# A change to a kernel

A Trainium2 kernel in raw Bass. Each change is traced through the code before it is run; then its result is given, and at the end why.

## The inputs

From the reference program:

~~~python
kernel_name = 'mk_macaron_d1_jaxref_r8_2f255a'
_drawn_inputs = setup_inputs
def setup_inputs(seed: int=0):
    np.random.seed(seed)
    _w = jnp.asarray
    def _L0_attn_setup():
        import jax, jax.numpy as jnp
        import numpy as np
        D_INNER = 256
        D_STATE = 16
        key = jax.random.key(seed)
        k1, k2 = jax.random.split(key)
        B, L = (4, 256)
        x = jax.random.normal(k1, (B, L, D_INNER), dtype=jnp.float32)
        A_init = jnp.arange(1, D_STATE + 1, dtype=jnp.float32)
        A_log = jnp.log(jnp.broadcast_to(A_init[None, :], (D_INNER, D_STATE)))
        D = jnp.ones((D_INNER,), dtype=jnp.float32)
        fan_in = D_INNER
        bound = 1.0 / np.sqrt(fan_in)
        W_xproj = jax.random.uniform(k2, (D_INNER + 2 * D_STATE, D_INNER), minval=-bound, maxval=bound, dtype=jnp.float32)
        return {'x': x, 'A_log': A_log, 'D': D, 'W_xproj': W_xproj}
    _L0_attn_in = _L0_attn_setup()
    def _L0_ffn_setup():
        import jax, jax.numpy as jnp
        import numpy as np
        E, TOPK, H, I, NSH = (8, 2, 256, 640, 2)
        B, S = (2, 128)
        key = jax.random.key(seed)
        ks = jax.random.split(key, 8)
        sc = 0.02
        return {'x': jax.random.normal(ks[0], (B, S, H), dtype=jnp.float32), 'w_router': jax.random.normal(ks[1], (E, H), dtype=jnp.float32), 'wg': jax.random.normal(ks[2], (E, I, H), dtype=jnp.float32) * sc, 'wu': jax.random.normal(ks[3], (E, I, H), dtype=jnp.float32) * sc, 'wd': jax.random.normal(ks[4], (E, H, I), dtype=jnp.float32) * sc, 'sg': jax.random.normal(ks[5], (NSH, I, H), dtype=jnp.float32) * sc, 'su': jax.random.normal(ks[6], (NSH, I, H), dtype=jnp.float32) * sc, 'sd': jax.random.normal(ks[7], (NSH, H, I), dtype=jnp.float32) * sc}
    _L0_ffn_in = _L0_ffn_setup()
    _d = {'L0_attn_x': _L0_attn_in['x'], 'L0_attn_A_log': _L0_attn_in['A_log'], 'L0_attn_D': _L0_attn_in['D'], 'L0_attn_W_xproj': _L0_attn_in['W_xproj'], 'L0_ffn_w_router': _L0_ffn_in['w_router'], 'L0_ffn_wg': _L0_ffn_in['wg'], 'L0_ffn_wu': _L0_ffn_in['wu'], 'L0_ffn_wd': _L0_ffn_in['wd'], 'L0_ffn_sg': _L0_ffn_in['sg'], 'L0_ffn_su': _L0_ffn_in['su'], 'L0_ffn_sd': _L0_ffn_in['sd']}
    _x0 = _d['L0_attn_x']
    _d['L0_attn_x'] = jax.random.normal(jax.random.fold_in(jax.random.key(seed), 1), (4, 256, 256), dtype=_x0.dtype)
    del _x0
    return _d
def setup_inputs(seed=0):
    import zlib
    import numpy as np
    out = dict(_drawn_inputs(seed))
    spreads = {'L0_attn_D': (1.0, 0.2)}
    factors = {'L0_ffn_w_router': 4.585, 'L0_ffn_wg': 3.966, 'L0_ffn_wu': 3.882, 'L0_ffn_wd': 3.939}
    for name, (base, spread) in spreads.items():
        noise = np.random.default_rng([zlib.crc32(name.encode()), seed]).standard_normal(out[name].shape)
        drawn = base * np.exp(spread * noise) if base else spread * noise
        out[name] = jnp.asarray(drawn.astype(out[name].dtype))
    for name, factor in factors.items():
        out[name] = (out[name] * factor).astype(out[name].dtype)
    return out
~~~

## The kernel

This version passes the check below. Parts that the changes do not touch are left out, as marked.

~~~python
import concourse.bass as bass
from concourse import mybir
from contextlib import ExitStack
P = 128
B, L, H = 4, 256, 256
N = 16
E, I, NSH = 8, 640, 2
HALF = 512
TT = HALF // P
KC = H // P
IC = I // P
GU = 2 * I
NE = E + NSH
XE = H + 2 * N
WHOLE = 5
GROUP = 32
# ... lines 17 to 19 left out
FREE0 = STATIC0 + MT * 3 * GROUP
OWN = [g for tile in MIXED for g in tile]
ROOM = [(P if e < WHOLE else 0) + GROUP * OWN.count(e) for e in range(E)]
GROUPS_MAX = 30
OVER_MAX = GROUPS_MAX - MT
ROWS = -(-(FREE0 + GROUPS_MAX * GROUP + P - GROUP) // P) * P
CLEARED = ROWS // P
# ... lines 27 to 33 stand in the diff
SHARED = [[("shared", E + k, t) for t in range(TT)] for k in range(NSH)]
ROUTED = [("whole", e, e) for e in range(WHOLE)] + [("mixed", None, m) for m in range(MT)]
ORDERS = [SHARED[0] + SHARED[1][:2] + ROUTED + SHARED[1][2:],
# ... lines 37 to 39 left out
SEGS = len(ORDERS)
SEG_TILES = len(ORDERS[0])
TILES = SEGS * SEG_TILES
# ... lines 43 to 69 left out
def half_states(first, n, part):
    a = PER_TILE * (n - first) - 1
    a, b = (a, a + 2) if part == 0 else (a + 2, a + PER_TILE)
    if n == first:
        a, b = (0, 0) if part == 0 else (0, 2)
    return range(a, b)
def slot_loads(h, m):
    return h * len(range(m % SLOTS, N, SLOTS)) + m // SLOTS + 1
HALVES = KC * N
PER_TILE = 3
SLOTS = 3
S1, S2, S3 = SEG_TILES, 2 * SEG_TILES, 3 * SEG_TILES
# ... lines 82 to 97 stand in the diff
]
def last_ahead_of_overflow(s):
    last = None
    for step in SCHEDULE:
        if step[0] in ("tiles", "scan"):
            last = step[2] - 1
        elif step[0] == "second":
            last = step[1]
        elif step == ("O", s):
            return last
NORM = {key: k for k, key in enumerate(x[1:] for x in SCHEDULE if x[0] == "N1")}
def build(nc, x_in, alog_in, d_in, wx_in, wr_in, wg_in, wu_in, wd_in, sg_in, su_in, sd_in,
          ident_in, upper_in, keys_in, slots_in, plan_in, out):
    fp32 = mybir.dt.float32
    i32 = mybir.dt.int32
# ... lines 113 to 115 left out
    xg_dram = [nc.dram_tensor(f"xg_rows{s}", [TT * P + ROWS, H], fp32, kind="Internal").ap() for s in range(2)]
    yg_dram = [nc.dram_tensor(f"yg_rows{s}", [ROWS, H], fp32, kind="Internal").ap() for s in range(2)]
    bc_dram = nc.dram_tensor("bc_rows", [2, 2 * N, HALF], fp32, kind="Internal").ap()
    ctx = ExitStack()
    with ctx:
        def sb(name, shape, dt=fp32):
            return ctx.enter_context(nc.sbuf_tensor(name, shape, dt))
        def sem(name):
            return ctx.enter_context(nc.semaphore(name))
        w_gu = sb("w_gu", [P, NE * KC * GU])
        w_dn = sb("w_dn", [P, NE * IC * H])
# ... lines 127 to 133 stand in the diff
        dpar = sb("dpar", [P, KC])
        aneg = sb("aneg", [P, KC * N])
        keys = sb("keys", [P, TT, E])
# ... lines 137 to 143 stand in the diff
        xt = sb("xt", [P, 2, KC, P])
        hb = sb("hb", [P, 2, I])
        ob = sb("ob", [P, 2, H])
# ... lines 147 to 152 left out
        xn = {"P": region[:, 0:1024].rearrange("p (t h) -> p t h", t=TT),
              "A": region[:, 1024:2048].rearrange("p (t h) -> p t h", t=TT)}
        bx = region[:, 1024:2048].rearrange("p (d t) -> p d t", d=KC)
        dt = region[:, 2048:3072].rearrange("p (d t) -> p d t", d=KC)
        dtx = region[:, 3072:4096].rearrange("p (d t) -> p d t", d=KC)
        xnt = sb("xnt", [P, KC, HALF])
# ... lines 159 to 164 stand in the diff
        st = sb("st", [P, TT, 6])
        mv = sb("mv", [P, TT, 2])
# ... lines 167 to 170 left out
        ex = sb("ex", [P, TT, E])
# ... lines 172 to 181 left out
        tf = sb("tf", [P, GROUPS_MAX])
# ... lines 183 to 188 left out
        ps = ctx.enter_context(nc.psum_tensor("ps", [P, 8 * 512], fp32))
# ... lines 190 to 193 left out
        bank6 = ps[:, 6 * 512:7 * 512]
        bank7 = ps[:, 7 * 512:8 * 512]
# ... lines 196 to 209 left out
        s_rows = [sem(f"s_rows{s}") for s in range(SEGS)]
# ... lines 211 to 220 left out
        s_xnt = sem("s_xnt")
        s_lg = sem("s_lg")
        s_neg = sem("s_neg")
        s_ex = sem("s_ex")
# ... lines 225 to 228 left out
        s_sc = [sem(f"s_sc{s}") for s in range(SEGS)]
# ... lines 230 to 236 left out
        s_bcs = sem("s_bcs")
        s_bcd = [sem(f"s_bcd{k}") for k in range(2)]
        s_boot = sem("s_boot")
        s_bcl = [sem(f"s_bcl{k}") for k in range(SLOTS)]
# ... lines 241 to 244 left out
        s_hc = sem("s_hc")
        s_acc = sem("s_acc")
# ... lines 247 to 253 stand in the diff
        s_h = sem("s_h")
        s_tr6 = sem("s_tr6")
# ... lines 256 to 263 left out
        s_odone = sem("s_odone")
        over_sems = ("oxg", "otr", "oxt", "ogu", "otanh", "oa", "oh", "ohp", "oht", "odn", "oev", "oy")
# ... lines 266 to 273 stand in the diff
        block = ctx.enter_context(nc.Block())
        @block.sync
        def _(sp):
            sp.dma_start(xres[:, 0:TT, :], x_in[0:HALF, :].rearrange("(t p) h -> p t h", p=P)).then_inc(s_xin, 16)
            for dst, src in ((ident[:, :], ident_in), (wr[:, :, :], wr_in), (keys[:, :, :], keys_in),
# ... lines 279 to 283 left out
            sp.dma_start(xg_dram[0][TT * P:TT * P + CLEARED * P, :].rearrange("(p a) h -> p a h", p=P),
                         zeros.rearrange("p (a h) -> p a h", a=1).to_broadcast([P, CLEARED, H])
                         ).then_inc(s_clr[0], 16)
            for dst, src in ((aneg[:, :], alog_in), (dpar[:, :], d_in), (wx[:, :, :], wx_in)):
# ... lines 288 to 292 left out
            def load_rows(n):
                q, m, rows = n % 2, index_of(n), xg_dram[segment(n) % 2]
                if kind_of(n) == "mixed":
                    a, b = TT * P + FREE0 + m * GROUP, TT * P + STATIC0 + m * 3 * GROUP
                    sp.dma_start(xg[0:GROUP, q, :], rows[a:a + GROUP, :]).then_inc(s_xg[q], 16)
                    sp.dma_start(xg[GROUP:P, q, :], rows[b:b + 3 * GROUP, :]).then_inc(s_xg[q], 16)
# ... lines 299 to 301 left out
            def store_rows(n):
# ... lines 303 to 306 left out
                if kind_of(n) == "mixed":
                    a, b = FREE0 + m * GROUP, STATIC0 + m * 3 * GROUP
                    sp.dma_start(rows[a:a + GROUP, :], ob[0:GROUP, q, :]).then_inc(s_y[q], 16)
                    sp.dma_start(rows[b:b + 3 * GROUP, :], ob[GROUP:P, q, :]).then_inc(s_y[q], 16)
                else:
                    sp.dma_start(rows[m * P:(m + 1) * P, :], ob[:, q, :]).then_inc(s_y[q], 16)
            def fetch_rows(m):
# ... lines 314 to 316 left out
                if m == first_shared_load(s):
                    sp.wait_ge(s_rows[s], 16)
                if m == first_routed(s):
                    sp.wait_ge(s_sc[s], N_SC)
# ... lines 321 to 323 left out
            def body(n):
                near = n + 4 < TILES and segment(n + 4) == segment(n)
                if near:
                    fetch_rows(n + 4)
                if routed(n):
                    store_rows(n)
                if not near:
                    fetch_rows(n + 4)
            def load_bc(h, m):
                sp.dma_start(bcs[m % SLOTS], bc_dram[h].rearrange("(c m) t -> m c t", c=2)[m:m + 1]
                             .to_broadcast([P, 2, HALF])).then_inc(s_bcl[m % SLOTS], 16)
            def states(first, n, part, h):
                for g in half_states(first, n, part):
                    m = g // KC + SLOTS
                    if g % KC == KC - 1 and m < N:
                        sp.wait_ge(s_hc, HALVES * h + g + 1)
                        load_bc(h, m)
            for step in SCHEDULE:
                kind = step[0]
                if kind == "start":
                    for e in EARLY:
                        load_weights(e)
                elif kind == "tiles":
                    for n in range(step[1], step[2]):
                        body(n)
                elif kind == "second":
                    body(step[1])
                elif kind == "scan":
                    first, last, h = step[1:]
                    sp.wait_ge(s_bcd[h], 16)
# ... lines 354 to 362 stand in the diff
                        body(n)
                        states(first, n, 1, h)
                elif kind == "O":
# ... lines 366 to 368 left out
                    sp.wait_ge(s_sc[s], N_SC)
# ... lines 370 to 372 left out
                    more = sp.value_load(limit[0:1, s:s + 1], min_val=0, max_val=OVER_MAX)
                    with sp.If(more > 0):
                        with sp.Fori(0, OVER_MAX) as i:
                            with sp.If(more > i):
                                sp.dma_start(xg_o, xg_dram[s % 2][bass.ds(i * GROUP + (TT * P + FREE0 + MT * GROUP), P), :]
# ... lines 378 to 388 left out
                elif kind == "C" and step[1] == 3 and step[3] == TT:
                    sp.wait_ge(s_comb, 4 * TT)
                    sp.wait_ge(s_ev, TILES - 1)
                    sp.dma_start(out[HALF:-P, :].rearrange("(t p) h -> p t h", p=P),
                                 xres[:, TT:2 * TT - 1, :]).then_inc(s_fin, 16)
            sp.wait_ge(s_ev, TILES)
# ... lines 395 to 397 left out
        def _(pe):
            held = []
            def banks_free():
                for semaphore, value in held:
# ... lines 402 to 404 left out
            def gate_up_fixed(n, c0, c1):
                p, e, t = n % 2, expert_of(n), index_of(n)
                for c in range(c0, c1):
                    for k in range(KC):
                        x = xt[:, p, k, :] if loaded(n) else xnt[:, k, t * P:(t + 1) * P]
                        last = nc.tensor.matmul(gup(p)[:, c * P:(c + 1) * P], w_gu4[:, e, k, c * P:(c + 1) * P], x,
                                                start=(k == 0), stop=(k == KC - 1))
                return last
            def gate_up_mixed(n, free, c0, c1):
                p = n % 2
                for a in range(c0, c1, 512):
                    b = min(a + 512, c1)
                    for k in range(KC):
                        for j in range(4):
# ... lines 419 to 423 left out
                            last = nc.tensor.matmul(gup(p)[r:r + GROUP, a:b], xt[:, p, k, r:r + GROUP], w,
                                                    start=(k == 0), stop=(k == KC - 1))
                return last
            def gate_up(n, free, c0, c1):
                return gate_up_mixed(n, free, c0 * P, c1 * P) if kind_of(n) == "mixed" else gate_up_fixed(n, c0, c1)
# ... lines 429 to 434 left out
            def down_mixed(n, free):
                p = n % 2
                for c in range(IC):
                    for j in range(4):
                        r = j * GROUP
                        if j == 0:
                            w = w_dn[:, bass.ds(free * (IC * H) + c * H, H)]
                        else:
                            w = w_dn4[:, MIXED[index_of(n)][j - 1], c, :]
                        ins = nc.tensor.matmul(outp(p)[r:r + GROUP, :], hb[:, p, c * P + r:c * P + r + GROUP], w,
                                               start=(c == 0), stop=(c == IC - 1))
                return ins
            def turn_rows(rows, dst):
                for k in range(KC):
                    last = nc.tensor.transpose(dst[:, k * P:(k + 1) * P], rows[:, k * P:(k + 1) * P], ident[:, :])
                return last
            def turn_hidden(h, dst):
                for c in range(IC):
# ... lines 453 to 459 stand in the diff
                if kind_of(n) == "mixed":
# ... lines 461 to 465 left out
            free = {}
            def rows_of(n):
                if n + 2 < TILES and loaded(n + 2):
                    pe.wait_ge(s_xg[n % 2], 16 * moves(n + 2, n % 2, loaded))
                    turn_rows(xg[:, n % 2, :], rows_turned(n % 2)).then_inc(s_tr, 1)
            def rest_of_gate_up(n):
                if n < TILES:
# ... lines 473 to 479 stand in the diff
                    first_use(n + 1, 1)
# ... lines 481 to 491 stand in the diff
                if kind_of(n) == "mixed":
                    pe.wait_ge(s_ht, mixed_upto(n))
                    down_mixed(n, free[n]).then_inc(s_dn, 1)
                else:
                    pe.wait_ge(s_h, n + 1)
                    rows_of(n)
                    down_fixed(n).then_inc(s_dn, 1)
            def body(n):
                first(n)
                second(n)
            def overflow(s):
# ... lines 503 to 505 left out
                more = pe.value_load(limit[0:1, s:s + 1], min_val=0, max_val=OVER_MAX)
# ... lines 507 to 540 left out
            for _ in range(FILL):
                nc.tensor.matmul(gup(0)[:, 0:H], ones[:, :], zeros, start=True, stop=True)
            pe.wait_ge(s_cst, 16 * N_CST)
            for step in SCHEDULE:
                kind = step[0]
                if kind == "T":
                    k = NORM[step[1:]]
                    banks_free()
                    for t in range(TT):
                        pe.wait_ge(s_xn, TT * k + t + 1)
                        for d in range(KC):
                            at = (t // 2 * 4 + d * 2 + t % 2) * P
                            last = nc.tensor.transpose(both_banks[:, at:at + P],
                                                       xn[step[1]][:, t, d * P:(d + 1) * P], ident[:, :])
                        if t % 2 == 1:
                            last.then_inc(s_xnp, 1)
# ... lines 557 to 570 stand in the diff
                    banks_free()
                    flat = both[:, :, :].rearrange("p t e -> p (t e)")
                    nc.tensor.matmul(bank7[:, 0:TT * E], upper[:, :], flat, start=True, stop=True)
                    nc.tensor.matmul(bank7[:, TT * E:2 * TT * E], ones[:, :], flat, start=True,
                                     stop=True).then_inc(s_rk, 1)
                    held[:] = [(s_rkc, s + 1)]
# ... lines 577 to 591 stand in the diff
                            pe.wait_ge(s_bcs, h + 1)
                        for d in range(KC):
                            last = nc.tensor.matmul(both_banks[:, o * HALF:(o + 1) * HALF],
                                                    wx[:, d, o * P:(o + 1) * P], xnt[:, d, :],
                                                    start=(d == 0), stop=(d == KC - 1))
                        last.then_inc(s_dtr, 1)
                    held[:] = [(s_dt, KC * (h + 1))]
                elif kind == "Y":
# ... lines 600 to 602 left out
                    for t in range(TT):
                        for d in range(KC):
                            last = nc.tensor.transpose(both_banks[:, (t * KC + d) * P:(t * KC + d + 1) * P],
                                                       xnt[:, d, t * P:(t + 1) * P], ident[:, :])
                        if t % 2 == 1:
                            last.then_inc(s_yt, 1)
                    held[:] = [(s_yadd, h + 1)]
                elif kind in ("tiles", "scan"):
                    for n in range(step[1], step[2]):
# ... lines 612 to 617 stand in the diff
                    overflow(step[1])
        @block.scalar
        def _(act):
# ... lines 621 to 625 left out
            def tanh(n):
                p = n % 2
                act.wait_ge(s_gate, n + 1)
                nc.scalar.activation(hb[:, p, :], gup(p)[:, 0:I], ACT.Tanh, scale=0.5).then_inc(s_tanh, 1)
            def first(n):
                q = n % 2
                if kind_of(n) == "mixed":
                    act.wait_ge(s_tr6, mixed_upto(n))
                    if n + 2 < TILES:
                        act.wait_ge(s_tr, turned(n + 2))
                    nc.scalar.activation(hb[:, q, :], hidden_turned(q), ACT.Copy).then_inc(s_ht, 1)
                if n + 1 < TILES:
                    if n > 0:
                        act.wait_ge(s_dn, n)
                    tanh(n + 1)
            def second(n):
                q = n % 2
                if n + 2 < TILES and loaded(n + 2):
                    act.wait_ge(s_tr, turned(n + 2))
                    nc.scalar.activation(xt[:, q, :, :].rearrange("p k m -> p (k m)"), rows_turned(q),
                                         ACT.Copy).then_inc(s_xtc, 1)
                if routed(n):
                    act.wait_ge(s_dn, n + 1)
                    before = moves(n - 1, q, routed)
                    if before:
                        act.wait_ge(s_y[q], 16 * before)
                    nc.scalar.activation(ob[:, q, :], outp(q), ACT.Copy).then_inc(s_ev, 1)
            def clear(dst, count, done):
                act.dma_start(dst.rearrange("(p a) h -> p a h", p=P),
                              zeros.rearrange("p (a h) -> p a h", a=1).to_broadcast([P, count, H])).then_inc(done, 16)
            def body(n):
                first(n)
                second(n)
                for e in LATE.get(n, ()):
                    for k, (dst, src) in enumerate(weights_of(e)):
                        act.dma_start(dst, src).then_inc(s_w[e][k], 16)
                if n == 9:
                    act.wait_ge(s_zero, 1)
                    clear(xg_dram[1][TT * P:TT * P + CLEARED * P, :], CLEARED, s_clr[1])
                if n == 10:
                    for k in range(2):
                        clear(yg_dram[k][OVER_ROW:, :], OVER_CLEARED, s_clr[2])
            def overflow(s):
                o = s_o[s]
                q = last_ahead_of_overflow(s) % 2
                act.wait_ge(s_pos, s + 1)
                more = act.value_load(limit[0:1, s:s + 1], min_val=0, max_val=OVER_MAX)
# ... lines 673 to 696 left out
            def states(first, n, part, h):
                for g in half_states(first, n, part):
                    m, d = g // KC, g % KC
                    if g == KC:
                        act.wait_ge(s_dtx, KC * (h + 1))
                        for k in range(KC):
                            ins = nc.scalar.activation(xnt[:, k, :], xnt[:, k, :], ACT.Copy, scale=dpar[:, k:k + 1])
# ... lines 704 to 707 left out
                        act.wait_ge(s_hc, HALVES * h + g - KC + 1)
                    bank = state_banks[:, d, :].rearrange("p (b t) -> p b t", b=2)
# ... lines 710 to 715 stand in the diff
                if kind == "T":
                    for b in range(2):
                        act.wait_ge(s_xnp, 2 * NORM[step[1:]] + b + 1)
# ... lines 719 to 739 stand in the diff
                    for n in range(step[1], step[2]):
                        body(n)
                elif kind == "scan":
                    start, last, h = step[1:]
                    for n in range(start, last):
                        states(start, n, 0, h)
# ... lines 746 to 751 stand in the diff
                elif kind == "O":
                    overflow(step[1])
        @block.gpsimd
        def _(pool):
            nc.gpsimd.memset(mhalf[:, :], -0.5).then_inc(s_ones, 1)
            pool.wait_ge(s_ones, 2)
            for step in SCHEDULE:
                kind = step[0]
                if kind == "N1":
                    pool.wait_ge(s_var, NORM[step[1:]] + 1)
                    nc.gpsimd.tensor_tensor(rs[:, :], ve[:, :], mhalf[:, :], ALU.pow).then_inc(s_pow, 1)
                elif kind == "N2":
                    if step[1] == "P" and first_shared_load(step[2]) is not None:
                        s = step[2]
                        pool.wait_ge(s_xn, TT * (NORM["P", s] + 1))
                        if s >= 2:
                            pool.wait_ge(s_tr, turned((s - 1) * SEG_TILES - 1))
                        pool.dma_start(xg_dram[s % 2][0:HALF, :].rearrange("(t p) h -> p t h", p=P),
                                       xn["P"]).then_inc(s_rows[s], 16)
                elif kind == "S":
                    s, part = step[1:]
                    if part == 1:
                        pool.wait_ge(s_sc[s], N_SC // 2)
# ... lines 775 to 780 left out
                    for t in range(part * (TT // 2), (part + 1) * (TT // 2)):
                        for j in range(2):
                            nc.gpsimd.indirect_dma_start(
                                out=xg_dram[s % 2],
                                out_offset=bass.IndirectOffsetOnAxis(ap=pos[:, s, j, t:t + 1], axis=0),
                                in_=xn["P"][:, t, :], in_offset=None).then_inc(s_sc[s], 16)
                elif kind == "G":
# ... lines 788 to 791 left out
                    if s == 2:
                        pool.wait_ge(s_sc[3], N_SC)
# ... lines 794 to 797 left out
                    for t in range(TT):
                        for j in range(2):
                            nc.gpsimd.indirect_dma_start(
                                out=gat[:, t, j, :], out_offset=None, in_=yg_dram[s % 2],
                                in_offset=bass.IndirectOffsetOnAxis(ap=ypos[:, s, j, t:t + 1], axis=0)
                                ).then_inc(s_gat[t], 16)
                        if t == TT // 2 - 1:
                            for u in range(TT // 2):
                                pool.wait_ge(s_gat[u], 2 * 16 * (s + 1))
# ... lines 807 to 813 stand in the diff
                        m, d = g // KC, g % KC
                        pool.wait_ge(s_bcl[m % SLOTS], 16 * slot_loads(h, m))
                        if m > 0:
                            pool.wait_ge(s_scan, HALVES * h + g - KC + 1)
                        nc.gpsimd.tensor_tensor(bx[:, d, :], dtx[:, d, :], bcs[m % SLOTS][:, 0, :],
                                                ALU.mult).then_inc(s_bx, 1)
# ... lines 820 to 822 left out
                    for g in range(HALVES):
# ... lines 824 to 830 left out
                        nc.gpsimd.tensor_tensor(xnt[:, d, :], xnt[:, d, :], hh[:, d, :], ALU.add).then_inc(s_acc, 1)
        @block.vector
        def _(dve):
# ... lines 834 to 842 left out
            def hidden(n):
# ... lines 844 to 846 left out
                nc.vector.scalar_tensor_tensor(out=h, in0=h, scalar=1.0, in1=gup(p)[:, 0:I],
                                               op0=ALU.add, op1=ALU.mult).then_inc(s_a, 1)
                dve.wait_ge(s_a, n + 1)
                dve.wait_ge(s_up, n + 1)
                nc.vector.tensor_tensor(h, h, gup(p)[:, I:GU], ALU.mult).then_inc(s_h, 1)
            def first(n):
                if n + 1 < TILES:
                    hidden(n + 1)
            def second(n):
                q = n % 2
                if not routed(n):
                    x = xres[:, segment(n) % 2 * TT + index_of(n), :]
                    dve.wait_ge(s_dn, n + 1)
                    nc.vector.scalar_tensor_tensor(out=x, in0=outp(q), scalar=0.25, in1=x,
                                                   op0=ALU.mult, op1=ALU.add).then_inc(s_ev, 1)
            def body(n):
                first(n)
                second(n)
            def overflow(s):
# ... lines 866 to 868 left out
                with dve.If(more > 0):
                    with dve.Fori(0, OVER_MAX) as i:
                        with dve.If(more > i):
                            dve.wait_ge(o["otanh"], i + 1)
                            nc.vector.scalar_tensor_tensor(out=hb_o, in0=hb_o, scalar=1.0, in1=gup(q)[:, 0:I],
                                                           op0=ALU.add, op1=ALU.mult).then_inc(o["oa"], 1)
                            dve.wait_ge(o["oa"], i + 1)
                            nc.vector.tensor_tensor(hb_o, hb_o, gup(q)[:, I:GU], ALU.mult).then_inc(o["oh"], 1)
# ... lines 877 to 881 left out
            def states(those, h):
                for g in those:
# ... lines 884 to 886 left out
                    nc.vector.tensor_tensor_scan(state_banks[:, d, :], state_banks[:, d, :], bx[:, d, :], 0.0,
                                                 ALU.mult, ALU.add).then_inc(s_scan, 1)
# ... lines 889 to 891 left out
                    nc.vector.tensor_tensor(hh[:, d, :], state_banks[:, d, :], bcs[m % SLOTS][:, 1, :],
                                            ALU.mult).then_inc(s_hc, 1)
# ... lines 894 to 903 left out
            def norm(k, kind, half):
                src = xres[:, half * TT:(half + 1) * TT, :]
                dve.wait_ge(s_pow, k + 1)
                link(nc.vector.tensor_tensor(rt[:, :], rs[:, :], rs[:, :], ALU.mult))
                link(nc.vector.tensor_tensor(rt[:, :], rt[:, :], ve[:, :], ALU.mult))
                link(nc.vector.tensor_scalar(rt[:, :], rt[:, :], -0.5, 1.5, ALU.mult, ALU.add))
                link(nc.vector.tensor_tensor(rt[:, :], rt[:, :], rs[:, :], ALU.mult))
                if kind == "P" and half == 1 and k == NORM["P", 1]:
                    dve.wait_ge(s_rows[0], 16)
                    dve.wait_ge(s_sc[0], N_SC)
# ... lines 914 to 924 stand in the diff
                for top, one in ((m1, one1), (m2, one2)):
                    link(nc.vector.tensor_reduce(top[:, :], sc[:, :, :], AX.X, ALU.max))
                    link(nc.vector.tensor_tensor(eq[:, :, :], sc[:, :, :], over_e(top[:, :]), ALU.is_equal))
                    link(nc.vector.tensor_tensor(eq[:, :, :], eq[:, :, :], keys[:, :, :], ALU.mult))
                    link(nc.vector.tensor_reduce(kk[:, :], eq[:, :, :], AX.X, ALU.max))
                    link(nc.vector.tensor_tensor(one[:, :, :], keys[:, :, :], over_e(kk[:, :]), ALU.is_equal))
                    if one is one1:
                        link(nc.vector.scalar_tensor_tensor(out=sc[:, :, :], in0=one[:, :, :], scalar=-2.0,
                                                            in1=sc[:, :, :], op0=ALU.mult, op1=ALU.add))
                nc.vector.tensor_tensor(both[:, :, :], one1[:, :, :], one2[:, :, :], ALU.add).then_inc(s_oh, 1)
                link(nc.vector.tensor_tensor(kk[:, :], m1[:, :], m2[:, :], ALU.add))
                link(nc.vector.reciprocal(kk[:, :], kk[:, :]))
                link(nc.vector.tensor_scalar(kk[:, :], kk[:, :], 0.25, None, ALU.mult))
                nc.vector.tensor_tensor(wgt[:, s, 0, :], m1[:, :], kk[:, :], ALU.mult)
                link(nc.vector.tensor_tensor(wgt[:, s, 1, :], m2[:, :], kk[:, :], ALU.mult))
            def route_rows(s):
                dve.wait_ge(s_rk, s + 1)
                nc.vector.tensor_copy(eq[:, :, :].rearrange("p t e -> p (t e)"), bank7[:, 0:TT * E])
                nc.vector.tensor_copy(tot[:, :, :].rearrange("p t e -> p (t e)"),
                                      bank7[:, TT * E:2 * TT * E]).then_inc(s_rkc, 1)
# ... lines 945 to 958 left out
                nc.vector.scalar_tensor_tensor(out=sc[:, :, :], in0=eq[:, :, :], scalar=P - 0.5,
                                               in1=over_t(step_on), op0=ALU.is_gt, op1=ALU.mult)
                link(nc.vector.tensor_tensor(both[:, :, :], eq[:, :, :], over_t(room), ALU.is_ge))
                link(nc.vector.tensor_tensor(both[:, :, :], both[:, :, :], over_t(ebase[:, :]), ALU.mult))
# ... lines 963 to 965 left out
                nc.vector.tensor_tensor(one1[:, :, :], one1[:, :, :], eq[:, :, :], ALU.mult)
                link(nc.vector.tensor_tensor(one2[:, :, :], one2[:, :, :], eq[:, :, :], ALU.mult))
# ... lines 968 to 973 left out
                link(nc.vector.tensor_tensor(
                    over, slots[:, :].rearrange("p (j a) -> p j a", a=1).to_broadcast([P, GROUPS_MAX, E]),
# ... lines 976 to 982 stand in the diff
                for t in range(t0, t1):
                    dve.wait_ge(s_gat[t], 2 * 16 * (s + 1))
                    for j in range(2):
                        ins = nc.vector.scalar_tensor_tensor(out=x[:, t, :], in0=gat[:, t, j, :],
                                                             scalar=wgt[:, s, j, t:t + 1], in1=x[:, t, :],
                                                             op0=ALU.mult, op1=ALU.add)
# ... lines 989 to 1006 left out
            for step in SCHEDULE:
                kind = step[0]
                if kind == "N1":
                    if step[1:] == ("P", 1):
                        dve.wait_ge(s_xin2, 16)
                    if step[1] == "A":
                        dve.wait_ge(s_ev, (step[2] + 1) * SEG_TILES)
                    variance(NORM[step[1:]], step[1], step[2] % 2)
# ... lines 1015 to 1021 stand in the diff
                        dve.wait_ge(s_alog, 1)
# ... lines 1023 to 1028 stand in the diff
                    combine(*step[1:])
# ... lines 1030 to 1036 stand in the diff
                                                       in1=dt[:, d, :], op0=ALU.max, op1=ALU.add).then_inc(s_dt, 1)
                        dve.wait_ge(s_dt, KC * h + d + 1)
                        dve.wait_ge(s_xnt, 2 * (NORM["A", h] + 1))
                        nc.vector.tensor_tensor(dtx[:, d, :], dt[:, d, :], xnt[:, d, :], ALU.mult).then_inc(s_dtx, 1)
# ... lines 1041 to 1048 left out
                elif kind == "tiles":
                    for n in range(step[1], step[2]):
                        body(n)
                    done = step[2]
                elif kind == "scan":
                    start, last, h = step[1:]
                    for n in range(start, last):
# ... lines 1056 to 1059 left out
                        body(n)
                        states(behind, h)
# ... lines 1062 to 1067 stand in the diff
                elif kind == "O":
                    overflow(step[1])
def kernel(L0_attn_x, L0_attn_A_log, L0_attn_D, L0_attn_W_xproj, L0_ffn_w_router, L0_ffn_wg, L0_ffn_wu,
           L0_ffn_wd, L0_ffn_sg, L0_ffn_su, L0_ffn_sd):
    import numpy as np
    import concourse.bacc as bacc
    from concourse.bass_utils import run_bass_kernel_spmd
    def split_in(w):
        w = np.swapaxes(np.asarray(w), -1, -2)
        w = w.reshape(w.shape[:-2] + (w.shape[-2] // P, P, w.shape[-1]))
        return np.swapaxes(w, -3, -2)
    expert_key = np.broadcast_to(np.arange(E, 0, -1, dtype=np.float32), (P, TT, E))
    slot = np.broadcast_to(np.arange(GROUPS_MAX, dtype=np.float32), (P, GROUPS_MAX))
    room_groups = [r // GROUP for r in ROOM]
    plan = np.concatenate([np.asarray(v, np.float32).ravel() for v in (ROOM, BASE, STEP, OVER, room_groups)])
    plan = np.broadcast_to(plan, (P, plan.size))
    ins = {
# ... lines 1085 to 1091 stand in the diff
        "upper": np.triu(np.ones((P, P), np.float32), 1),
        "keys": expert_key, "slots": slot, "plan": plan,
    }
    ins = {k: np.ascontiguousarray(v) for k, v in ins.items()}
    nc = bacc.Bacc("TRN2", target_bir_lowering=False, num_devices=1)
    args = [nc.dram_tensor("in_" + k, v.shape, mybir.dt.from_np(v.dtype), kind="ExternalInput").ap() for k, v in ins.items()]
    out = nc.dram_tensor("out", (B * L, H), mybir.dt.float32, kind="ExternalOutput").ap()
    build(nc, *args, out)
    got = run_bass_kernel_spmd(nc, [{"in_" + k: v for k, v in ins.items()}], core_ids=[0])
    return np.asarray(got.results[0]["out"]).reshape(B, L, H)
~~~

## The check

Each version is built for the chip and then run in the instruction-level simulator with its race detector on. The run must end, and the outputs must be finite and agree with the reference within bounds. A version can fail by a data race, a semaphore race, a deadlock, NaN or inf, wrong values, a read of memory that it has not written, or a refusal by the build. The simulator fills memory that was never written with NaN and refuses most reads of bytes that still belong to an earlier tile. The race detector takes semaphore waits and drains, with what follows from them, as order. Queue order serves between TensorE's matmuls and transposes, except in the row-tile case below; on another engine it does not order a compute instruction's write after an earlier compute instruction's read, whatever the distance. It also counts as data races, when nothing orders them, two engines on one PSUM bank and 32-partition quadrant, reads included; two matmuls from different row tiles of one tiling mode into one bank and quadrant; and two Pool instructions in which different Q7 cores both read or both write the same 16 partitions, the cores being counted from each operand's start partition. A wait on an engine's compute instruction covers its earlier compute instructions. Most reads of SBUF or PSUM bytes last written under another tensor's name are refused, padding included.

## Change 1, to the kernel above

~~~diff
--- before.py
+++ after.py
@@ -27,7 +27,7 @@
 OVER_ROW = FREE0 + MT * GROUP
 OVER_CLEARED = (ROWS - OVER_ROW) // P
 STEPS = 16
-FILL = 15
+FILL = 12
 BASE = [P * e if e < WHOLE else STATIC0 + GROUP * OWN.index(e) for e in range(E)]
 STEP = [STATIC0 + GROUP * OWN.index(e) - P - P * e if e < WHOLE and e in OWN else 0 for e in range(E)]
 OVER = [FREE0 - ROOM[e] - BASE[e] - STEP[e] for e in range(E)]
@@ -82,16 +82,16 @@
 SCHEDULE = [
     ("N1", "P", 0), ("N2", "P", 0), ("T", "P", 0), ("R1", 0), ("start",), ("R2", 0), ("S", 0, 0), ("S", 0, 1),
     ("tiles", 0, 6), ("N1", "P", 1), ("N2", "P", 1), ("tiles", 6, 8), ("T", "P", 1), ("tiles", 8, 9), ("R1", 1),
-    ("tiles", 9, 10), ("R2", 1), ("S", 1, 0), ("S", 1, 1), ("tiles", 10, S1 - 2), ("O", 0), ("G", 0),
+    ("scored", 9, 1), ("second", 9), ("R2", 1), ("S", 1, 0), ("S", 1, 1), ("tiles", 10, S1 - 2), ("O", 0), ("G", 0),
     ("tiles", S1 - 2, S1 - 1), ("C", 0, 0, 2), ("tiles", S1 - 1, S1), ("C", 0, 2, 3), ("first", S1), ("C", 0, 3, TT),
     ("N1", "A", 0), ("second", S1), ("N2", "A", 0), ("first", S1 + 1), ("T", "A", 0), ("second", S1 + 1), ("X1", 0),
     ("scan", S1 + 2, S1 + 13, 0), ("first", S1 + 13), ("Y", 0), ("N1", "P", 2), ("N2", "P", 2), ("second", S1 + 13),
     ("O", 1), ("G", 1), ("first", S1 + 14), ("T", "P", 2), ("second", S1 + 14), ("R1", 2),
-    ("tiles", S1 + 15, S1 + 16), ("R2", 2), ("S", 2, 0), ("tiles", S2 - 1, S2), ("C", 1, 0, TT), ("N1", "A", 1),
+    ("scored", S1 + 15, 2), ("second", S1 + 15), ("R2", 2), ("S", 2, 0), ("tiles", S2 - 1, S2), ("C", 1, 0, TT), ("N1", "A", 1),
     ("S", 2, 1), ("tiles", S2, S2 + 1), ("N2", "A", 1), ("first", S2 + 1), ("T", "A", 1), ("second", S2 + 1), ("X1", 1),
     ("scan", S2 + 2, S2 + 13, 1), ("first", S2 + 13), ("Y", 1), ("N1", "P", 3), ("N2", "P", 3), ("second", S2 + 13),
     ("first", S2 + 14), ("T", "P", 3), ("second", S2 + 14), ("O", 2), ("R1", 3),
-    ("tiles", S2 + 15, S2 + 16), ("R2", 3), ("S", 3, 0), ("S", 3, 1), ("G", 2),
+    ("scored", S2 + 15, 3), ("second", S2 + 15), ("R2", 3), ("S", 3, 0), ("S", 3, 1), ("G", 2),
     ("tiles", S2 + 16, S3 + 6), ("C", 2, 0, TT), ("tiles", S3 + 6, S3 + 13), ("O", 3), ("G", 3),
     ("tiles", S3 + 13, TILES - 2), ("C", 3, 0, 2), ("first", TILES - 2), ("C", 3, 2, TT), ("second", TILES - 2),
     ("tiles", TILES - 1, TILES),
@@ -127,7 +127,7 @@
         w_gu4 = w_gu[:, :].rearrange("p (e k i) -> p e k i", e=NE, k=KC)
         w_dn4 = w_dn[:, :].rearrange("p (e c h) -> p e c h", e=NE, c=IC)
         wx = sb("wx", [P, KC, XE])
-        wr = sb("wr", [P, KC, E])
+        wr = sb("wr", [P, KC, GROUP])
         ident = sb("ident", [P, P])
         upper = sb("upper", [P, P])
         ones = sb("ones", [P, P])
@@ -137,7 +137,7 @@
         slots = sb("slots", [P, GROUPS_MAX])
         plan = sb("plan", [P, 5 * E])
         room, base, step_on, over_on, room_groups = (plan[:, k * E:(k + 1) * E] for k in range(5))
-        table = sb("table", [1, SEGS * GROUPS_MAX], i32)
+        table = sb("table", [1, 2 * GROUPS_MAX], i32)
         limit = sb("limit", [1, SEGS], i32)
         xres = sb("xres", [P, 2 * TT, H])
         xg = sb("xg", [P, 2, H])
@@ -159,6 +159,7 @@
         hh = sb("hh", [P, KC, HALF])
         bcb = sb("bcb", [P, 2, 2, HALF])
         bcs = [bcb[:, 0, :, :], bcb[:, 1, :, :], region[:, 0:1024].rearrange("p (c t) -> p c t", c=2)]
+        turned_logits = hh[:, 1, 0:P]
         zeros = bcb[:, 0, 0, 0:H]
         over = hh[:, 0, 0:GROUPS_MAX * E].rearrange("p (j e) -> p j e", e=E)
         needs = hh[:, 0, GROUPS_MAX * E:(GROUPS_MAX + STEPS) * E].rearrange("p (e c) -> p e c", c=STEPS)
@@ -247,7 +248,7 @@
         s_yt = sem("s_yt")
         s_yadd = sem("s_yadd")
         s_xg = [sem(f"s_xg{k}") for k in range(2)]
-        s_xt0c = sem("s_xt0c")
+        s_lgc = sem("s_lgc")
         s_gate = sem("s_gate")
         s_up = sem("s_up")
         s_tanh = sem("s_tanh")
@@ -266,8 +267,8 @@
         s_o = [{name: sem(f"s_{name}{s}") for name in over_sems} for s in range(SEGS)]
         N_CST = 6
         N_SC = 2 * TT * 16
-        EARLY = (E + 1, 0, 1)
-        LATE = {3: (2,), 4: (3, 4), 5: (5,), 6: (6,), 7: (7,)}
+        EARLY = (E + 1, 0)
+        LATE = {3: (1, 2), 4: (3, 4), 5: (5,), 6: (6,), 7: (7,)}
         def weights_of(e):
             g, u, d, k = (wg_in, wu_in, wd_in, e) if e < E else (sg_in, su_in, sd_in, e - E)
             return ((w_gu4[:, e, :, 0:I], g[k]), (w_gu4[:, e, :, I:GU], u[k]), (w_dn4[:, e, :, :], d[k]))
@@ -354,9 +355,10 @@
                     for s in range(2):
                         sp.wait_ge(s_clr[s], 16)
                     sp.wait_ge(s_clr[2], 32)
-                    sp.wait_ge(s_rows[1 + h], 16)
-                    sp.wait_ge(s_sc[1 + h], N_SC)
                     for m in range(SLOTS):
+                        if m == SLOTS - 1:
+                            sp.wait_ge(s_rows[1 + h], 16)
+                            sp.wait_ge(s_sc[1 + h], N_SC)
                         load_bc(h, m)
                     for n in range(first, last):
                         states(first, n, 0, h)
@@ -453,7 +455,7 @@
                     ins = nc.tensor.transpose(dst[:, c * P:(c + 1) * P], h[:, c * P:(c + 1) * P], ident[:, :])
                 return ins
             def free_expert(s, group):
-                return pe.value_load(table[0:1, bass.ds(s * GROUPS_MAX + group, 1)], min_val=0, max_val=E - 1)
+                return pe.value_load(table[0:1, bass.ds(s % 2 * GROUPS_MAX + group, 1)], min_val=0, max_val=E - 1)
             def first_use(n, k):
                 if n >= SEG_TILES:
                     return
@@ -473,7 +475,11 @@
                     if n > 1:
                         pe.wait_ge(s_ev, n - 1)
                     gate_up(n, free[n], 8, 2 * IC).then_inc(s_up, 1)
-            def first(n):
+            def turn_logits(s):
+                pe.wait_ge(s_lgc, s + 1)
+                nc.tensor.transpose(bank6[:, P:2 * P], turned_logits, ident[:, :]).then_inc(s_lg, 1)
+                held[:] = [(s_neg, s + 1)]
+            def first(n, router=None):
                 q = n % 2
                 if n + 1 < TILES:
                     first_use(n + 1, 0)
@@ -481,11 +487,15 @@
                     if loaded(n + 1):
                         pe.wait_ge(s_xtc, turned(n + 1))
                     free[n + 1] = free_expert(segment(n + 1), index_of(n + 1)) if kind_of(n + 1) == "mixed" else None
-                    gate_up(n + 1, free[n + 1], 0, 8).then_inc(s_gate, 1)
+                    gate_up(n + 1, free[n + 1], 0, 4)
+                if router is not None:
+                    turn_logits(router)
                 if kind_of(n) == "mixed":
                     pe.wait_ge(s_h, n + 1)
                     turn_hidden(hb[:, q, :], hidden_turned(q)).then_inc(s_tr6, 1)
                     rows_of(n)
+                if n + 1 < TILES:
+                    gate_up(n + 1, free[n + 1], 4, 8).then_inc(s_gate, 1)
                 rest_of_gate_up(n + 1)
             def second(n):
                 first_use(n, 2)
@@ -557,14 +567,13 @@
                     held[:] = [(s_xnt, 2 * (k + 1))]
                 elif kind == "R1":
                     s = step[1]
-                    for t in range(TT):
-                        if t % 2 == 0:
-                            pe.wait_ge(s_xnt, 2 * NORM["P", s] + t // 2 + 1)
-                        for d in range(KC):
-                            last = nc.tensor.matmul(bank6[:, t * E:(t + 1) * E], xnt[:, d, t * P:(t + 1) * P],
-                                                    wr[:, d, :], start=(d == 0), stop=(d == KC - 1))
+                    pe.wait_ge(s_xnt, 2 * (NORM["P", s] + 1))
+                    for d in range(KC):
+                        for t in range(TT):
+                            last = nc.tensor.matmul(bank6[t * GROUP:(t + 1) * GROUP, 0:P], wr[:, d, :],
+                                                    xnt[:, d, t * P:(t + 1) * P], start=(d == 0), stop=(d == KC - 1))
                     last.then_inc(s_lg, 1)
-                    held[:] = [(s_neg, s + 1)]
+                    held[:] = []
                 elif kind == "R2":
                     s = step[1]
                     pe.wait_ge(s_oh, s + 1)
@@ -577,15 +586,18 @@
                 elif kind == "start":
                     weights_in(E, 0)
                     weights_in(E, 1)
-                    gate_up(0, None, 0, 8).then_inc(s_gate, 1)
+                    gate_up(0, None, 0, 4)
+                    turn_logits(0)
+                    gate_up(0, None, 4, 8).then_inc(s_gate, 1)
                     gate_up(0, None, 8, 2 * IC).then_inc(s_up, 1)
                 elif kind == "X1":
                     h = step[1]
                     pe.wait_ge(s_xnt, 2 * (NORM["A", h] + 1))
                     banks_free()
                     for d in range(KC):
-                        last = nc.tensor.matmul(bank7[0:2 * N, :], wx[:, d, H:XE], xnt[:, d, :],
-                                                start=(d == 0), stop=(d == KC - 1))
+                        for t in range(TT):
+                            last = nc.tensor.matmul(bank7[t * 2 * N:(t + 1) * 2 * N, 0:P], wx[:, d, H:XE],
+                                                    xnt[:, d, t * P:(t + 1) * P], start=(d == 0), stop=(d == KC - 1))
                     last.then_inc(s_bcp, 1)
                     for o in range(KC):
                         if o == KC - 1:
@@ -612,6 +624,8 @@
                         body(n)
                 elif kind == "first":
                     first(step[1])
+                elif kind == "scored":
+                    first(step[1], step[2])
                 elif kind == "second":
                     second(step[1])
                 elif kind == "O":
@@ -710,6 +724,9 @@
                     nc.scalar.activation(bank[:, :, 0:1], pre[:, 0, 0:2].rearrange("p (b t) -> p b t", t=1), ACT.Copy)
                     nc.scalar.activation(bank[:, :, 1:L], dt[:, d, :].rearrange("p (b t) -> p b t", b=2)[:, :, 1:L],
                                          ACT.Exp, scale=aneg[:, d * N + m:d * N + m + 1]).then_inc(s_ab, 1)
+            def exponentials(s):
+                act.wait_ge(s_neg, s + 1)
+                nc.scalar.activation(ex[:, :, :], ex[:, :, :], ACT.Exp).then_inc(s_ex, 1)
             nc.scalar.preload_act_table_set("exp_and_others")
             for step in SCHEDULE:
                 kind = step[0]
@@ -719,21 +736,19 @@
                         ins = nc.scalar.activation(xnt[:, :, b * 2 * P:(b + 1) * 2 * P],
                                                    state_banks[:, b, :].rearrange("p (d t) -> p d t", d=KC), ACT.Copy)
                         ins.then_inc(s_xnt, 1)
-                elif kind == "R1":
-                    act.wait_ge(s_neg, step[1] + 1)
-                    nc.scalar.activation(ex[:, :, :], ex[:, :, :], ACT.Exp).then_inc(s_ex, 1)
                 elif kind == "start":
+                    exponentials(0)
                     tanh(0)
                 elif kind == "R2" and step[1] == 1:
                     act.wait_ge(s_par, 48)
                     nc.scalar.activation(aneg[:, :], aneg[:, :], ACT.Exp).then_inc(s_alog, 1)
                 elif kind == "X1":
                     h = step[1]
+                    nc.scalar.preload_act_table_set("natural_log_exp_and_others")
                     for d in range(KC):
                         act.wait_ge(s_dtr, KC * h + d + 1)
                         link(nc.scalar.activation(dt[:, d, :], state_banks[:, d, :], ACT.Abs))
                         link(nc.scalar.activation(dt[:, d, :], dt[:, d, :], ACT.Exp, scale=-1.0))
-                    for d in range(KC):
                         nc.scalar.activation(dt[:, d, :], dt[:, d, :], ACT.Ln, bias=1.0).then_inc(s_lnp, 1)
                     nc.scalar.preload_act_table_set("exp_and_others")
                 elif kind == "tiles":
@@ -746,6 +761,9 @@
                         body(n)
                         states(start, n, 1, h)
                 elif kind == "first":
+                    first(step[1])
+                elif kind == "scored":
+                    exponentials(step[2])
                     first(step[1])
                 elif kind == "second":
                     second(step[1])
@@ -807,7 +825,8 @@
                 elif kind == "X1":
                     h = step[1]
                     pool.wait_ge(s_bcs, h + 1)
-                    pool.dma_start(bc_dram[h], hh[0:2 * N, 0, :]).then_inc(s_bcd[h], 16)
+                    pool.dma_start(bc_dram[h].rearrange("n (t l) -> t n l", t=TT),
+                                   hh[:, 0, 0:P]).then_inc(s_bcd[h], 16)
                 elif kind == "scan":
                     h = step[3]
                     def input_of(g):
@@ -914,11 +933,14 @@
                 for t in range(TT):
                     nc.vector.tensor_scalar(xn[kind][:, t, :], src[:, t, :], mv[:, t, 0:1], rt[:, t:t + 1],
                                                   ALU.subtract, ALU.mult).then_inc(s_xn, 1)
+            def copy_logits(s):
+                dve.wait_ge(s_lg, 2 * s + 1)
+                nc.vector.tensor_copy(turned_logits, bank6[:, 0:P]).then_inc(s_lgc, 1)
             def route_scores(s):
                 dve.wait_ge(s_cst, 16 * N_CST)
-                dve.wait_ge(s_lg, s + 1)
-                nc.vector.tensor_scalar(ex[:, :, :].rearrange("p t e -> p (t e)"), bank6[:, 0:TT * E], -1.0, 88.0,
-                                        ALU.mult, ALU.min).then_inc(s_neg, 1)
+                dve.wait_ge(s_lg, 2 * s + 2)
+                logits = bank6[:, P:2 * P].rearrange("p (t e) -> p t e", t=TT)
+                nc.vector.tensor_scalar(ex[:, :, :], logits[:, :, 0:E], -1.0, 88.0, ALU.mult, ALU.min).then_inc(s_neg, 1)
                 dve.wait_ge(s_ex, s + 1)
                 link(nc.vector.tensor_scalar(sc[:, :, :], ex[:, :, :], 1.0, None, ALU.add))
                 link(nc.vector.reciprocal(sc[:, :, :], sc[:, :, :]))
@@ -976,7 +998,7 @@
                     over_t(cum[:, :], GROUPS_MAX), ALU.is_ge))
                 link(nc.vector.tensor_reduce(tf[:, :], over, AX.X, ALU.add))
                 nc.vector.tensor_scalar(limit[0:1, s:s + 1], cum[0:1, E - 1:E], float(-MT), 0.0, ALU.add, ALU.max)
-                nc.vector.tensor_scalar(table[0:1, s * GROUPS_MAX:(s + 1) * GROUPS_MAX], tf[0:1, :],
+                nc.vector.tensor_scalar(table[0:1, s % 2 * GROUPS_MAX:(s % 2 + 1) * GROUPS_MAX], tf[0:1, :],
                                         float(E - 1), None, ALU.min).then_inc(s_pos, 1)
             def combine(s, t0, t1):
                 x = xres[:, s % 2 * TT:(s % 2 + 1) * TT, :]
@@ -1015,7 +1037,7 @@
                 elif kind == "N2":
                     norm(NORM[step[1:]], step[1], step[2] % 2)
                 elif kind == "R1":
-                    route_scores(step[1])
+                    copy_logits(step[1])
                 elif kind == "R2":
                     route_rows(step[1])
                     if step[1] == 1:
@@ -1023,6 +1045,7 @@
                         nc.vector.tensor_scalar(aneg[:, :], aneg[:, :], -1.0, None, ALU.mult).then_inc(s_aneg, 1)
                         dve.wait_ge(s_aneg, 1)
                 elif kind == "start":
+                    route_scores(0)
                     hidden(0)
                 elif kind == "C":
                     dve.wait_ge(s_ev, done)
@@ -1030,7 +1053,7 @@
                 elif kind == "X1":
                     h = step[1]
                     dve.wait_ge(s_bcp, h + 1)
-                    nc.vector.tensor_copy(hh[0:2 * N, 0, :], bank7[0:2 * N, :]).then_inc(s_bcs, 1)
+                    nc.vector.tensor_copy(hh[:, 0, 0:P], bank7[:, 0:P]).then_inc(s_bcs, 1)
                     for d in range(KC):
                         dve.wait_ge(s_lnp, KC * h + d + 1)
                         nc.vector.scalar_tensor_tensor(out=dt[:, d, :], in0=state_banks[:, d, :], scalar=0.0,
@@ -1062,6 +1085,9 @@
                     done = last
                 elif kind == "first":
                     first(step[1])
+                elif kind == "scored":
+                    route_scores(step[2])
+                    first(step[1])
                 elif kind == "second":
                     second(step[1])
                     done = step[1] + 1
@@ -1085,7 +1111,7 @@
         "x": np.asarray(L0_attn_x).reshape(B * L, H),
         "alog": np.swapaxes(np.asarray(L0_attn_A_log).reshape(KC, P, N), 0, 1).reshape(P, KC * N),
         "d": np.asarray(L0_attn_D).reshape(KC, P).T,
-        "wx": split_in(L0_attn_W_xproj), "wr": split_in(L0_ffn_w_router),
+        "wx": split_in(L0_attn_W_xproj), "wr": np.pad(split_in(L0_ffn_w_router), ((0, 0), (0, 0), (0, GROUP - E))),
         "wg": split_in(L0_ffn_wg), "wu": split_in(L0_ffn_wu), "wd": split_in(L0_ffn_wd),
         "sg": split_in(L0_ffn_sg), "su": split_in(L0_ffn_su), "sd": split_in(L0_ffn_sd),
         "ident": np.eye(P, dtype=np.float32),
~~~

### Trace

1. Hunks in order.
- FILL 15→12.
- SCHEDULE: tiles 9, S1+15 and S2+15 become ("scored", n, s) plus ("second", n).
- wr becomes [P, KC, 32].
- table has two halves, indexed by s % 2.
- turned_logits = hh[:,1,0:128].
- s_xt0c is renamed s_lgc.
- EARLY/LATE: expert 1 moves to ACT's tile 3.
- SP scan: the s_rows/s_sc waits move to before slot 2's load.
- PE: turn_logits, and the gate split 0-4 / 4-8.
- R1 writes bank6 by quadrants; X1 writes bank7 by quadrants.
- ACT: exponentials, the Ln loop merged, one table preload, a "scored" branch.
- Pool: bc_dram store through a rearranged view.
- DVE: copy_logits, a new route_scores, "scored", the X1 copy.
- Host: wr is padded.

2. Router matmul. `bank6[t*GROUP:(t+1)*GROUP, 0:P]` with lhsT `wr[:, d, :]` (128x32) and rhs 128x128 gives a 32x128 output. For t=0..3 the quadrants are 0, 32, 64, 96. Does interleaving four open groups break accumulation? The Trainium skill's PSUM page says `first_mm` clears bank × written quadrants, so d=0 at t=1 leaves quadrant 0 alone. All four use every row of the array, so only column tiles differ. The sums hold.

3. Layout of the logits. The copy puts partition 32t+e, column token, into turned_logits; the transpose gives partition token, column 32t+e. `rearrange("p (t e) -> p t e", t=TT)` then `[:, :, 0:E]` picks 8 of 32. Host padding runs on the last axis of a (P, KC, E) array, giving 32. Values match the old layout. The transpose reads 128 written partitions and 128 written columns.

4. Semaphores. For s=0: R1 makes s_lg 1, DVE waits 2*0+1, copies, s_lgc=1; PE waits 1, transposes, s_lg=2; DVE waits 2, s_neg=1; ACT exponentials wait s_neg 1, s_ex=1. For s=3: 7, 4, 8, 4. Is bank6 hit by two engines? The transpose follows the copy by s_lgc, DVE's read follows by s_lg, and the next user waits `held = [(s_neg, s+1)]`. `held[:] = []` between R1 and the turn matters only if a bank6/7 user stands between them; after R1 comes "start" or "scored" (with only tile 0's or n+1's gate matmuls ahead of the turn), so none is visible.

5. Gate split. gate_up_mixed over 0..512 then 512..1024 issues the same ranges as 0..1024 did. s_gate still rises once, after chunk 8. For a mixed n, ACT waits s_tr6 before s_gate of n+1, and PE now does turn_hidden before s_gate: no cycle, since turn_hidden waits s_h n+1, produced by DVE in first(n-1).

6. Expert 1. LATE 3 issues it on ACT inside `body(3)`; segment 0's order places four plus two shared tiles first, so expert 1 is tile 7. Tile 3 is in ("tiles", 0, 6), so body runs. The load is issued.

7. That raises the same question for tile 9: what else is attached to ACT's `body(n)`? The printed code has
`if n == 9: act.wait_ge(s_zero, 1); clear(xg_dram[1][TT * P:...], CLEARED, s_clr[1])`
and `if n == 10:` two clears to s_clr[2]. These statements stand in body, after `first(n)` and `second(n)`.
The new schedule has ("tiles", 8, 9), ("R1", 1), ("scored", 9, 1), ("second", 9), then ("tiles", 10, S1-2). On ACT, "scored" runs `exponentials(step[2])` and `first(step[1])`; "second" runs `second(step[1])`. Neither calls body. ACT therefore calls body for 0..8 and 10 onward, never for 9. No hunk changes `if n == 9`.

8. Who else raises s_clr[1]? SP's printed clear targets xg_dram[0] and s_clr[0]; ACT's n == 10 clears go to s_clr[2]. The only printed increment of s_clr[1] is the lost one. Lines 279-283 and 288-292 are left out, but the old program's clear of xg_dram[1] is the ACT one.

9. Who waits? SP at ("scan", S1+2, S1+13, 0): `for s in range(2): sp.wait_ge(s_clr[s], 16)`. With s=1 the value stays 0. SP stops there, never issues `load_bc(0, 0)`, so s_bcl[0] stays 0. Pool waits `s_bcl[0]` 16 for its first bx product; DVE's scan then lacks bx, and PE and ACT stall later for rows and states. Nothing reaches the output stores.

10. Could another failure come earlier? The clear should precede the segment 1 scatter into xg_dram[1]; the waits before it (lines 775-780) are left out. If they include s_clr[1], Pool stops even earlier, at ("S", 1, 0). If not, segment 1's routed loads might read never-written padding rows of xg_dram[1] before the scan; where those tiles sit in ORDERS[1] is left out. The scatter and the clear both write that DRAM, so the old code needed an order between them, which favours the wait.

11. Remaining places. X1: bank7 quadrants t*32, then `hh[:, 0, 0:P]` holds partition 32t+n; the destination view "t n l" of bc_dram[h] runs in the same t, n, l order, so values match. The view is 3-D against a 2-D source with equal element count; whether the builder accepts that is not shown. The merged Ln loop follows the linked Exp; s_lnp still counts KC per h. The scan's slots 0 and 1 are in bcb, and slot 2 is `region[:, 0:1024]`, which is xn["P"], so delaying s_rows/s_sc to m=2 is enough. Space: wr grows 192 bytes a partition, table shrinks.

12. Weighing: the routing and PSUM rewrites close. The certain fault is the dropped clear at tile 9 with its s_clr[1] wait still standing in SP's first scan. A read of unwritten padding is possible only if Pool's left-out lines lack the wait, and a shape refusal of the bc store is less likely. The forecast is a hang.

Verdict before the run: it deadlocks (chance of passing: 4 in 100).

### Result

The version deadlocked.

~~~text
DeadlockException: Deadlock detected!
simulate(): machine quiescent with 24 timeline(s) still parked — deadlock:
  The program has branches, so an instruction said to be still to come may never run.
  Core 0: PL is stuck at I-5975 (EventSemaphore, just before kernel.py:801): s_clr1 (Sem136) is 0 and must be >= 16. Nothing found on this core adds to it.
  Core 0: ACT is stuck at I-5185 (Activation, kernel.py:659): s_tr (Sem198) is 11 and must be >= 12. PE I-1739 (Matmult, kernel.py:451) would add 1, but comes 6 instructions after I-1732, where PE is stuck; 38 more instructions would add to it.
  Core 0: DVE is stuck at I-6977 (TensorScalarPtr, kernel.py:1008): s_gat0 (Sem165) is 0 and must be >= 32. PL I-6008 (DMACopy, kernel.py:818) would add 
~~~

## Trying a fix

Step 7 found the fault: the `n == 9` clear sits in a `body` that ACT no longer calls for tile 9. Pool's wait for `s_clr1` at 16, with nothing adding to it, is step 10's early stop. `body(8)` still runs, ahead of ("S", 1, 0).

~~~diff
--- before.py
+++ after.py
@@ -674,5 +674,5 @@
                     for k, (dst, src) in enumerate(weights_of(e)):
                         act.dma_start(dst, src).then_inc(s_w[e][k], 16)
-                if n == 9:
+                if n == 8:
                     act.wait_ge(s_zero, 1)
                     clear(xg_dram[1][TT * P:TT * P + CLEARED * P, :], CLEARED, s_clr[1])
~~~

ACT runs `body(8)` through ("tiles", 8, 9), so the clear is issued once and `s_clr[1]` reaches 16 for Pool and for SP's scan. The clear touches no rows that segment 0 uses, and `LATE` and tile 10 keep their bodies. No space or count changes. The remaining risk is a fault that the early stop hid, in the new X1 layout, the halved `table` or the reuse of `hh`; their printed waits appear to close. Chance of passing: 87 in 100.

The patched version passed the check.

The run confirms that the lost clear was the fault and that no second one stood behind it in the simulator; the patched version was not run on a chip. The patch cures it: the clear is issued again, with no wait added and no part of the change given up. ACT queues it one tile earlier. `second(n)`, which tile 9 still runs, was another place. Late work in `body` stays exposed to another split.

## Why change 1 failed

The rule is that a wait whose only increment is not issued never ends; it follows from the code and the message. Before the change, ("tiles", 9, 10) sent tile 9 through ACT's `body`, which issued the clear. A chip would hang too (not run); the Trainium skill's page on debugging hangs lists unsatisfiable semaphore waits as a cause.

The trace in hindsight. The forecast was right. Step 7 decided it, with step 8 for the missing increment. Step 6 holds: `SHARED[0] + SHARED[1][:2]` is 4 + 2 = 6 tiles (0 to 5), then expert 0 is tile 6 and expert 1 tile 7. Step 7 is right about tile 9 but false at "10 onward": tiles run by separate "first" and "second" steps, such as S1, do not go through ACT's `body` either. Step 10 rested on left-out lines; the result settles its doubt, since Pool does wait on s_clr[1] and parks there before SP's scan matters. Step 9 finds a wait that could not pass, but is false about where the run stops: it has SP stop at its s_clr[1] wait and Pool wait on s_bcl[0] behind SP's scan. Pool parks earlier, as step 10 allowed, so its X1 store never raises s_bcd[0], for which SP waits ahead of s_clr[1]. Step 11 left the "t n l" store view open; the program was built and simulated, which settles that the builder takes it, and the pass of the patched version bears out its values.

To carry over. When a schedule entry is split into finer steps, list for each engine everything its combined handler did for that index, including one-off `if n == 9` work, and check that the split steps still issue each semaphore's increments.
